# A change to a kernel

A Trainium2 kernel in raw Bass. Each change is traced through the code before it is run; then its result is given, and at the end why.

## The inputs

From the reference program:

~~~python
kernel_name = 'mk_lm_tower_d2_tok_ids256_r4_97fa5b'
~~~

The reference program's inputs, by name, type and shape:

~~~text
x: int32 [32, 512]
itok_BS_0_255: int32 [32, 512]
itok_BS_0_511: int32 [32, 512]
itok_BS_0_127: int32 [32, 512]
itok_BS_0_63: int32 [32, 512]
itok_BS_0_3: int32 [32, 512]
L0_tok_E_et: float32 [64, 16]
L0_tok_E_fc: float32 [64, 16]
L0_tok_E_sc: float32 [128, 16]
L0_tok_E_of: float32 [128, 16]
L0_tok_E_tt: float32 [64, 16]
L0_tok_E_rc: float32 [4, 16]
L0_tok_W: float32 [64, 96]
L0_tok_b: float32 [64]
L0_tok_gamma: float32 [64]
L0_tok_beta: float32 [64]
L0_attn_pre_g: float32 [64]
L0_attn_pre_b: float32 [64]
L0_attn_post_g: float32 [64]
L0_attn_post_b: float32 [64]
L0_attn_norm_w: float32 [2, 64]
L0_attn_inproj_w: float32 [2, 512, 64]
L0_attn_conv_w: float32 [2, 256, 1, 4]
L0_attn_conv_b: float32 [2, 256]
L0_attn_xproj_w: float32 [2, 48, 256]
L0_attn_dtproj_w: float32 [2, 256, 16]
L0_attn_dtproj_b: float32 [2, 256]
L0_attn_A_log: float32 [2, 256, 16]
L0_attn_D_param: float32 [2, 256]
L0_attn_outproj_w: float32 [2, 64, 256]
L0_attn_normf_w: float32 [64]
L0_ffn_Wg: float32 [8, 64]
L0_ffn_bg: float32 [8]
L0_ffn_W1: float32 [8, 256, 64]
L0_ffn_b1: float32 [8, 256]
L0_ffn_W2: float32 [8, 64, 256]
L0_ffn_b2: float32 [8, 64]
L1_attn_Wq: float32 [64, 64]
L1_attn_bq: float32 [64]
L1_attn_Wk: float32 [64, 64]
L1_attn_bk: float32 [64]
L1_attn_Wv: float32 [64, 64]
L1_attn_bv: float32 [64]
L1_attn_Wo: float32 [64, 64]
L1_attn_bo: float32 [64]
L1_ffn_gate_w: float32 [64, 16]
L1_ffn_gate_b: float32 [16]
L1_ffn_w1: float32 [16, 64, 128]
L1_ffn_b1: float32 [16, 128]
L1_ffn_w2: float32 [16, 128, 64]
L1_ffn_b2: float32 [16, 64]
L1_ffn_gamma: float32 [64]
L1_ffn_beta: float32 [64]
~~~

## The kernel

This version passes the check below. Parts that the changes do not touch are left out, as marked.

~~~python
from contextlib import ExitStack
import concourse.bass as bass
from concourse import mybir
ALU = mybir.AluOpType
ACT = mybir.ActivationFunctionType
F32 = mybir.dt.float32
BF16 = mybir.dt.bfloat16
I32 = mybir.dt.int32
AX = mybir.AxisListType.X
P = 128
CREDIT = 2
DEEP = 4
EPS = 1e-5
DROPPED = -1e30
def wait_all(eng, passed, *waits):
    for sem, value in waits:
        eng.wait_ge(sem, value)
    eng.sem_inc(passed, 1)
class Steps:
    def __init__(self, eng, sem, base, passed=None):
        self.eng, self.sem, self.base, self.n, self.passed = eng, sem, base, 0, passed
    def then(self, ins):
        ins.then_inc(self.sem, 1)
        self.n += 1
        if self.passed is not None:
            wait_all(self.eng, self.passed, (self.sem, self.base + self.n))
        else:
            self.eng.wait_ge(self.sem, self.base + self.n)
def spread(ap, shape):
    return ap.to_broadcast(shape)
class Net:
    def __init__(self, nc, ctx, t, B, S, D):
        self.nc, self.t, self.B, self.S, self.D = nc, t, B, S, D
        self.T = S // P
        self.H = ctx.enter_context(nc.sbuf_tensor("H", [P, B, self.T, D], F32))
        self.kept_h = nc.dram_tensor("kept_h", [P, B, self.T, D], F32)
        self.ident = ctx.enter_context(nc.sbuf_tensor("ident", [P, P], F32))
        self.used = []
    def semaphore(self, ctx, name):
        sem = ctx.enter_context(self.nc.semaphore(name))
# ... lines 41 to 49 left out
def token_stage(net, X):
    nc, t, B, S, D, T = net.nc, net.t, net.B, net.S, net.D, net.T
    PAIRS = B // 2
    N = 2 * S
    NT = 2 * T
    NK = 4
    IDS_RING = 4
    Z_RING = 3
    KW = t["tok_W"].shape[0]
    SHAPE = [P, NT, D]
    H_STEPS = 3
    with ExitStack() as ctx:
        def sb(name, shape, dt=F32):
            return ctx.enter_context(nc.sbuf_tensor(name, shape, dt))
        def sem(name):
            return net.semaphore(ctx, name)
# ... lines 66 to 71 left out
        pos = sb("pos", [KW, NK, D])
# ... lines 73 to 77 left out
        rest = sb("rest", [P, NK, D])
        vocab = sb("vocab", [P, NK])
        affine = sb("affine", [P, 4, D])
        half = sb("half", [P, NT])
# ... lines 82 to 105 left out
        x_scaled, x_done = sem("x_scaled"), sem("x_done")
# ... lines 107 to 147 left out
        def _(pool):
# ... lines 149 to 163 left out
            def root_h(p):
# ... lines 165 to 170 left out
                nc.gpsimd.tensor_tensor(rstd_h[k][:], rstd_h[k][:], half[:], ALU.pow).then_inc(rstd_h_ready, 1)
            def finish(p):
# ... lines 173 to 176 left out
                nc.gpsimd.tensor_tensor(x, x, vec(3), ALU.add).then_inc(x_done, 1)
# ... lines 178 to 223 left out
        def _(dve):
# ... lines 225 to 264 left out
            def affine_h(p):
# ... lines 266 to 276 left out
                nc.vector.scalar_tensor_tensor(cen[k][:], mean[:].unsqueeze(2).to_broadcast(SHAPE), -1.0 / D, h[k][:],
                                               ALU.mult, ALU.add).then_inc(cen_ready, 1)
# ... lines 279 to 295 left out
        def _(pe):
# ... lines 297 to 304 left out
            for p in range(PAIRS):
# ... lines 306 to 308 left out
                for m in range(NT):
                    for tile in range(NK):
                        for part in range(3):
                            last = nc.tensor.matmul(z[p % Z_RING][:, m, :], hot[p % 2][:, tile, m * P:(m + 1) * P],
# ... lines 313 to 325 stand in the diff
SLOTS = 3
ON_POOL = (0, 4, 8, 12)
def states_in_order(NS):
    return [n for n in range(NS) if n not in ON_POOL] + list(ON_POOL)
def mamba_stage(net, X, layer):
    nc, t, B, S, D, T = net.nc, net.t, net.B, net.S, net.D, net.T
    NC, NS = t["m_A_log"].shape[2:4]
    R = t["m_dtproj_w"].shape[1]
    PART = 2 * NS
    DT0 = 3 * PART
# ... lines 336 to 341 left out
    with ExitStack() as ctx:
        def sb(name, shape, dt=F32):
            return ctx.enter_context(nc.sbuf_tensor(f"m{L}_{name}", shape, dt))
        def sem(name):
            return net.semaphore(ctx, f"m{L}_{name}")
# ... lines 347 to 353 stand in the diff
        conv_b = sb("conv_b", [P, NC])
        w_x = sb("w_x", [P, NC, P])
        w_dt = sb("w_dt", [P, NC * P])
        dt_b = sb("dt_b", [P, NC])
        decay = sb("decay", [P, NC, NS])
        skip = sb("skip", [P, NC])
        w_skip = sb("w_skip", [P, NC, P])
# ... lines 361 to 369 stand in the diff
        raw = sb("raw", [P, 2 * NC, S])
        ug = [sb(f"ug{k}", [P, 2 * NC, S]) for k in range(2)]
        u = [ug[k][:, 0:NC] for k in range(2)]
        gate = [ug[k][:, NC:2 * NC] for k in range(2)]
        dt = [sb(f"dt{k}", [P, NC, S]) for k in range(2)]
# ... lines 375 to 391 stand in the diff
        W0, W1, Cb = bank("W0", S), bank("W1", S), bank("Cb", S)
        Y = bank("Y", NC, S)
# ... lines 394 to 404 stand in the diff
        exact_part_ready, dt_ready, dtu_ready = sem("exact_part_ready"), sem("dt_ready"), sem("dtu_ready")
        b_stored, b_loaded = sem("b_stored"), [sem(f"b_loaded{k}") for k in range(2)]
# ... lines 407 to 409 left out
        yg_ready, out_ready, x_done = sem("yg_ready"), sem("out_ready"), sem("x_done")
        pool_passed, act_passed, sp_passed = sem("pool_passed"), sem("act_passed"), sem("sp_passed")
# ... lines 412 to 424 stand in the diff
        def _(sp):
            sp.dma_start(w_in[:], t["m_in_w"][L]).then_inc(loaded, 16)
            for pair in range(2):
                for copy in range(2):
                    sp.dma_start(w_conv[copy * D:(copy + 1) * D, pair, :],
                                 t["m_conv_w"][L, 3 - 2 * pair - copy].partition_broadcast(D)).then_inc(loaded, 16)
# ... lines 431 to 433 left out
            sp.dma_start(w_dt[DT0:DT0 + R, :], t["m_dtproj_w"][L]).then_inc(loaded, 16)
            sp.dma_start(dt_b[:], t["m_dtproj_b"][L]).then_inc(loaded, 16)
            sp.dma_start(skip[:], t["m_D"][L]).then_inc(loaded, 16)
            sp.dma_start(w_out[:], t["m_out_w"][L]).then_inc(loaded, 16)
            sp.dma_start(decay[:], t["m_A_log"][L]).then_inc(decay_ready, 16)
            def store_rows(r, k):
                wait_all(sp, sp_passed, (hi_ready, r + 1))
                sp.dma_start(b_rows[k].ap(), ssm[DT0 + R:DT0 + R + NS, :]).then_inc(b_stored, 16)
                sp.dma_start(c_rows[k].ap(), ssm[NV:NS, :]).then_inc(b_stored, 16)
            def load_c(r, k):
                wait_all(sp, sp_passed, (b_stored, r * 32 + 32))
                if not (isinstance(r, int) and r == 0):
                    wait_all(sp, sp_passed, (pool_hc_ready, r * NP))
                sp.dma_start(Cs[:], c_rows[k].ap().partition_broadcast(P)).then_inc(c_loaded, 16)
            def load_b(r, k, g):
                if isinstance(r, int) and r == 0 and g < 2:
                    wait_all(sp, sp_passed, (b_stored, 32))
                else:
                    wait_all(sp, sp_passed, (b_stored, r * 32 + 32))
                    wait_all(sp, sp_passed, (dbu_ready, r * NS + (RING + (g - 1) * LOAD)))
                rows_of_b = b_rows[k].ap()[g * LOAD:(g + 1) * LOAD].partition_broadcast(P)
# ... lines 455 to 461 stand in the diff
                        load_c(r, k)
                if more:
                    store_rows(r + 1, 1 - k)
# ... lines 465 to 479 stand in the diff
                nc.gpsimd.tensor_tensor(pos[:], pos[:], ex[:], ALU.subtract).then_inc(exact_part_ready, 1)
            def step_sizes(r, k):
                pool.wait_ge(exact_part_ready, r + 1)
# ... lines 483 to 489 stand in the diff
                nc.gpsimd.tensor_tensor(dtu[:], dt[k][:], u[k], ALU.mult).then_inc(dtu_ready, 1)
                pool.wait_ge(dtu_ready, r + 1)
            def state_input(r, k, n):
# ... lines 493 to 497 left out
                nc.gpsimd.tensor_tensor(dBu[n % RING][:], dtu[:], Bs[g % 2][:, n % LOAD, :].unsqueeze(1).to_broadcast([P, NC, S]),
                                        ALU.mult).then_inc(dbu_ready, 1)
            def times_c(r, n):
# ... lines 501 to 504 left out
                if not (isinstance(r, int) and r == 0 and j < 2):
                    pool.wait_ge(pool_summed, r * NP + (j - 1))
# ... lines 507 to 526 stand in the diff
                    weighted_u(r + 1, 1 - k)
                else:
                    times_c(r, ON_POOL[-1])
            rows(pool, first, body)
        @block.scalar
        def _(act):
            act.wait_ge(decay_ready, 16)
            nc.scalar.activation(decay[:], decay[:], ACT.Exp).then_inc(decay_ready, 1)
# ... lines 535 to 538 left out
            act.wait_ge(pads, 2)
            def row(r):
                return X[:, bass.ds(r, 1)].rearrange("p a t d -> p (a t) d")
# ... lines 542 to 547 stand in the diff
                    last = nc.scalar.activation(xn[:, m], row(r)[:, m].unsqueeze(1).to_broadcast([P, 2, D]), ACT.Identity,
                                                scale=rstd[:, m:m + 1])
                last.then_inc(xn_ready, 1)
            def copy_xT(r):
                act.wait_ge(xT_ps_ready, r + 1)
                act.wait_ge(proj_ready, r * 4)
                nc.scalar.copy(xT[0:D, 2:S + 2], W1[0:D, :])
                nc.scalar.copy(xT[D:2 * D, 3:S + 3], W1[D:2 * D, :]).then_inc(xT_ready, 1)
            def stage(r, pieces):
                act.wait_ge(silu_done, r)
                for j in pieces:
                    act.wait_ge(proj_ready, r * 4 + (j + 1))
                    bias = conv_b[:, j:j + 1] if j < NC else 0.0
                    nc.scalar.activation(raw[:, j, :], (W0, W1)[j % 2][:], ACT.Identity, bias=bias).then_inc(staged, 1)
            def activate(r, k):
                act.wait_ge(staged, r * 4 + 4)
                if not (isinstance(r, int) and r == 0):
                    act.wait_ge(yg_ready, r - 1)
                nc.scalar.activation(ug[k][:], raw[:], ACT.Silu).then_inc(silu_done, 1)
            def high_part(r, k):
                act.wait_ge(ssm_ready, r + 1)
                act.wait_ge(dt_ps_ready, r * 2)
                if not (isinstance(r, int) and r == 0):
                    act.wait_ge(cb_ready, r * NV - NV)
                act.wait_ge(b_stored, r * 32)
# ... lines 573 to 583 stand in the diff
                    act.wait_ge(dt_ready, r)
                    act.wait_ge(lost_ready, r)
                act.wait_ge(dt_ps_ready, r * 2 + (c + 1))
                nc.scalar.activation(ex[:, c, :], W[:], ACT.Abs, bias=dt_b[:, c:c + 1]).then_inc(abs_ready, 1)
                nc.scalar.activation(pos[:, c, :], W[:], ACT.Relu, bias=dt_b[:, c:c + 1]).then_inc(dt_ps_read, 1)
            def softplus_exp(r):
                act.wait_ge(abs_ready, r * 2 + 2)
# ... lines 591 to 602 stand in the diff
                    act.wait_ge(dt_ready, r + 1)
                before = i - SLOTS if i >= SLOTS else max(range(i, NS * NC, SLOTS)) - NS * NC
                act.wait_ge(scan_done, r * (NS * NC) + (SCANS + before + 1))
                nc.scalar.activation(dA[:, i % SLOTS, :], dt[k][:, c, :], ACT.Exp, scale=decay[:, c, n:n + 1]).then_inc(da_ready, 1)
# ... lines 607 to 638 stand in the diff
                        normalise(r + 2)
                    if more and i == MAMBA_SCALAR["softplus1"]:
                        softplus(r + 1, 1)
                    if more and i == MAMBA_SCALAR["softplus_exp"]:
                        softplus_exp(r + 1)
                    if more and i == MAMBA_SCALAR["softplus_one"]:
# ... lines 645 to 650 stand in the diff
                        stage(r + 2, (0,))
                    if norm and i == MAMBA_SCALAR["stage_u1"]:
                        stage(r + 2, (1,))
            rows(act, first, body)
        @block.vector
        def _(dve):
            dve.wait_ge(loaded, 16 * LOADS)
            st = Steps(dve, w_step, 0)
            for k in range(3):
                rows_k = net.ident[0:DT0, k * PART:k * PART + NS]
# ... lines 661 to 670 stand in the diff
            dve.sem_inc(scan_done, SCANS)
            dve.sem_inc(hc_ready, NV)
            def row(r):
                return X[:, bass.ds(r, 1)].rearrange("p a t d -> p (a t) d")
# ... lines 675 to 691 stand in the diff
            def scan(r, n):
                q = r * NS + n
                dve.wait_ge(dbu_ready, q + (RING + 1))
                before = n - RING if n >= RING else n - RING + NS
                row_before = r if n >= RING else r - 1
                if before in ON_POOL:
                    if not (isinstance(r, int) and r == 0 and n < RING):
# ... lines 699 to 701 left out
                for c in range(NC):
                    i = n * NC + c
                    dve.wait_ge(da_ready, q * NC + (c + 1))
                    nc.vector.tensor_tensor_scan(hs[n % RING][:, c, :], dA[:, i % SLOTS, :], dBu[n % RING][:, c, :], 0.0,
                                                 ALU.mult, ALU.add).then_inc(scan_done, 1)
            def times_c(r, n):
# ... lines 708 to 711 left out
                nc.vector.tensor_tensor(hC[place[n] % 2][:], hs[n % RING][:], Cb[:].unsqueeze(1).to_broadcast([P, NC, S]),
# ... lines 713 to 718 left out
            def residual(r):
                dve.wait_ge(out_ready, r + 1)
# ... lines 721 to 732 stand in the diff
                        times_c(r, n - 1)
                    if back and n == 0:
                        times_c(r - 1, NS - 1)
                    if back and n == MAMBA_VECTOR["gate_output"]:
# ... lines 737 to 748 stand in the diff
                    times_c(r, NS - 1)
                    gated(r, k)
                    residual(r)
            rows(dve, first, body)
        @block.tensor
        def _(pe):
# ... lines 755 to 757 left out
            def transpose(r):
                pe.wait_ge(xn_ready, r + 1)
                pe.wait_ge(dt_ps_read, r * NC)
                for m in range(T):
                    last = nc.tensor.transpose(W1[:, m * P:(m + 1) * P], xn[:, m].rearrange("p a d -> p (a d)"), net.ident[:])
                last.then_inc(xT_ps_ready, 1)
            def project_u(r, c):
# ... lines 765 to 767 left out
                for pair in range(2):
                    last = nc.tensor.matmul((W0, W1)[c][:], w_u[:, pair, c * P:(c + 1) * P],
                                            xT[:, 2 - 2 * pair:2 - 2 * pair + S], start=(pair == 0), stop=(pair == 1))
                last.then_inc(proj_ready, 1)
            def project_gate(r):
                pe.wait_ge(staged, r * 4 + 2)
                for c in range(NC):
                    nc.tensor.matmul((W0, W1)[c][:], w_g[c * D:(c + 1) * D, :], xT[c * D:(c + 1) * D, 2 + c:2 + c + S],
                                     start=True, stop=True).then_inc(proj_ready, 1)
            def project_ssm(r, k):
                pe.wait_ge(silu_done, r + 1)
                pe.wait_ge(staged, r * 4 + 4)
# ... lines 780 to 799 stand in the diff
            def skip_path(r, k):
# ... lines 801 to 803 left out
            def sum_state(r, n):
# ... lines 805 to 807 left out
                for c in range(NC):
                    last = nc.tensor.matmul(Y[:, c, :], net.ident[:], hC[place[n] % 2][:, c, :], start=(n == BY_VECTOR[0]),
# ... lines 810 to 817 left out
            def output(r, more):
                pe.wait_ge(yg_ready, r + 1)
                if more:
                    pe.wait_ge(staged, (r + 2) * 4 + 3)
                else:
                    pe.wait_ge(dt_ps_read, B * NC)
                    pe.wait_ge(x_done, r)
                for m in range(T):
                    for c in range(NC):
                        last = nc.tensor.matmul(W0[:, m * D:(m + 1) * D], yg[:, c, m * P:(m + 1) * P], w_out[:, c, :],
                                                start=(c == 0), stop=(c == NC - 1))
                last.then_inc(out_ready, 1)
            def first():
                transpose(0)
                for c in range(NC):
# ... lines 833 to 845 stand in the diff
                    elif more:
                        c_row(r + 1, 1 - k, BY_VECTOR[0])
                    sum_state(r, n)
                    if n - 6 in ON_POOL:
                        sum_pool_state(r, n - 6, 0)
                    if n - 7 in ON_POOL:
                        sum_pool_state(r, n - 7, 1)
                    if n == NS - 1:
                        for c in range(NC):
                            sum_pool_state(r, ON_POOL[-1], c)
                    if n == MAMBA_TENSOR["skip"]:
                        skip_path(r, k)
                    if back and n == MAMBA_TENSOR["output"]:
# ... lines 859 to 866 stand in the diff
                        if norm and n == MAMBA_TENSOR[f"project_u{c}"]:
                            project_u(r + 2, c)
                    if norm and n == MAMBA_TENSOR["project_gate"]:
                        project_gate(r + 2)
                if not more:
                    output(r, False)
            rows(pe, first, body)
def mamba_end_stage(net, X):
    nc, t, B, S, D, T = net.nc, net.t, net.B, net.S, net.D, net.T
    G = 4 if B % 4 == 0 else 2
    GROUPS = B // G
    SHAPE = [P, G * T, D]
    with ExitStack() as ctx:
        def sb(name, shape, dt=F32):
            return ctx.enter_context(nc.sbuf_tensor(f"e_{name}", shape, dt))
        def sem(name):
            return net.semaphore(ctx, f"e_{name}")
        affine = sb("affine", [P, 3, D])
        half = sb("half", [P, G * T])
        total_x, rstd_x = sb("total_x", [P, G * T]), sb("rstd_x", [P, G * T])
        total, rstd = sb("total", [P, G * T]), sb("rstd", [P, G * T])
# ... lines 888 to 892 left out
        sq_x_ready, ssq_ready, rstd_x_ready = sem("sq_x_ready"), sem("ssq_ready"), sem("rstd_x_ready")
        cen_ready, sq_ready, var_ready, rstd_ready = sem("cen_ready"), sem("sq_ready"), sem("var_ready"), sem("rstd_ready")
        w_ready, added, pool_passed = sem("w_ready"), sem("added"), sem("pool_passed")
# ... lines 896 to 915 left out
        def _(pool):
            nc.gpsimd.memset(half[:], -0.5).then_inc(set_up, 1)
            pool.wait_ge(set_up, 1)
            pool.wait_ge(loaded, 48)
            def inverse_root(st, src, dst, ready):
                st.then(nc.gpsimd.tensor_scalar(dst[:], src[:], 1.0 / D, EPS, ALU.mult, ALU.add))
                nc.gpsimd.tensor_tensor(dst[:], dst[:], half[:], ALU.pow).then_inc(ready, 1)
            def one_group(i, k, turn, more):
                st = Steps(pool, pool_step, i * POOL_STEPS + 1, pool_passed)
                if more:
                    wait_all(pool, pool_passed, (ssq_ready, i + 2))
                    inverse_root(st, total_x, rstd_x, rstd_x_ready)
                wait_all(pool, pool_passed, (var_ready, i + 1))
                inverse_root(st, total, rstd, rstd_ready)
                wait_all(pool, pool_passed, (w_ready, i + 1))
                st.then(nc.gpsimd.tensor_tensor(w[:], w[:], vec(1), ALU.mult))
                st.then(nc.gpsimd.tensor_tensor(w[:], w[:], vec(2), ALU.add))
                wait_all(pool, pool_passed, (kept_loaded[k], turn * 16 + 16))
                nc.gpsimd.tensor_tensor(rows(X, i), kept[k][:], w[:], ALU.add).then_inc(added, 1)
            POOL_STEPS = 4
            pool.wait_ge(ssq_ready, 1)
# ... lines 937 to 943 left out
        def _(act):
            def square_x(i):
                nc.scalar.activation(sq_x[:], rows(X, i), ACT.Square).then_inc(sq_x_ready, 1)
            def square(i):
                act.wait_ge(cen_ready, i + 1)
                nc.scalar.activation(sq[:], cen[:], ACT.Square).then_inc(sq_ready, 1)
            square_x(0)
            with act.Fori(0, GROUPS - 1) as i:
                act.wait_ge(ssq_ready, i + 1)
# ... lines 953 to 956 left out
        def _(dve):
            dve.wait_ge(loaded, 48)
            def sum_squares_x(i):
                dve.wait_ge(sq_x_ready, i + 1)
                nc.vector.reduce_sum(total_x[:], sq_x[:], axis=AX).then_inc(ssq_ready, 1)
            def one_group(i, more):
# ... lines 963 to 967 left out
                nc.vector.scalar_tensor_tensor(cen[:], total[:].unsqueeze(2).to_broadcast(SHAPE), -1.0 / D, v[:],
                                               ALU.mult, ALU.add).then_inc(cen_ready, 1)
# ... lines 970 to 972 left out
                dve.wait_ge(sq_ready, i + 1)
                nc.vector.reduce_sum(total[:], sq[:], axis=AX).then_inc(var_ready, 1)
                dve.wait_ge(rstd_ready, i + 1)
# ... lines 976 to 990 left out
def experts_stage(net, name, final_out):
    nc, t, B, S, D, T = net.nc, net.t, net.B, net.S, net.D, net.T
    E = t[f"{name}_gate"].shape[1]
# ... lines 994 to 997 left out
    RING = 4
# ... lines 999 to 1003 left out
    with ExitStack() as ctx:
        def sb(n, shape, dt=F32):
            return ctx.enter_context(nc.sbuf_tensor(f"{name}_{n}", shape, dt))
        def sem(n):
            return net.semaphore(ctx, f"{name}_{n}")
        def bank(n, *shape):
            return ctx.enter_context(nc.psum_tensor(f"{name}_{n}", [P, *shape], F32))
# ... lines 1011 to 1022 left out
        half = sb("half", [P, T])
        total, rstd = sb("total", [P, T]), sb("rstd", [P, T])
# ... lines 1025 to 1034 left out
        parts = sb("parts", [P, T, 3, E], BF16)
# ... lines 1036 to 1048 left out
        var_ready, rstd_ready, xn_ready, x_kept_ready = sem("var_ready"), sem("rstd_ready"), sem("xn_ready"), sem("x_kept_ready")
# ... lines 1050 to 1057 left out
        pool_passed, pe_passed, dve_passed = sem("pool_passed"), sem("pe_passed"), sem("dve_passed")
# ... lines 1059 to 1097 left out
        def _(pool):
# ... lines 1099 to 1130 left out
            def body(r, k, back, more, norm, turn=0):
                if final:
                    keep_x(r, k)
                if norm:
                    inverse_root(r + 2)
                if final and back:
                    store_row(r - 1, 1 - k, turn)
# ... lines 1138 to 1152 left out
        def _(act):
# ... lines 1154 to 1160 left out
            def copy_xT(r, k):
# ... lines 1162 to 1184 left out
            def body(r, k, back, more, norm):
                for i in range(Q):
                    relu(r, i)
                    if back and i == EXPERT_SCALAR["yT"]:
                        copy_yT(r - 1)
                    if more and i == EXPERT_SCALAR["exp"]:
                        weigh(r + 1)
                    if more and i == EXPERT_SCALAR["combT"]:
                        copy_combT(r + 1, 1 - k)
                    if more and i == EXPERT_SCALAR["xT"]:
                        copy_xT(r + 1, 1 - k)
                if not more:
                    copy_yT(r)
            rows(act, first, body)
        @block.vector
        def _(dve):
# ... lines 1201 to 1227 left out
            def normalise(r, k):
# ... lines 1229 to 1312 left out
            def body(r, k, back, more, norm):
                for i in range(Q):
                    if more and i == EXPERT_VECTOR["find_best"]:
                        find_best(r + 1)
                    if more and i == EXPERT_VECTOR["find_rest"]:
                        find_rest(r + 1)
                    if more and i == EXPERT_VECTOR["find_second"]:
                        find_second(r + 1)
                    if more and i == EXPERT_VECTOR["softmax"]:
                        softmax(r + 1)
                    if more and i == EXPERT_VECTOR["split"]:
                        split(r + 1)
                    if norm and i == EXPERT_VECTOR["centre"]:
                        centre(r + 2)
                    if norm and i == EXPERT_VECTOR["variance"]:
                        variance(r + 2)
                    if norm and i == EXPERT_VECTOR["normalise"]:
                        normalise(r + 2, k)
                    if back and i == EXPERT_VECTOR["take"]:
                        take(r - 1, 1 - k)
                    if back and final and i == EXPERT_VECTOR["centre_out"]:
                        centre_out(r - 1)
                    if back and final and i == EXPERT_VECTOR["variance_out"]:
                        variance_out(r - 1)
                    ahead = i + LEAD
                    if ahead % PER == 0 and ahead < Q:
                        scale_x(r, k, ahead // PER)
                    elif ahead % PER == 0 and more:
                        scale_x(r + 1, 1 - k, (ahead - Q) // PER)
                if not more:
                    take(r, k)
                    if final:
                        centre_out(r)
                        variance_out(r)
            rows(dve, first, body)
        @block.tensor
        def _(pe):
# ... lines 1350 to 1418 left out
            def body(r, k, back, more, norm):
                for i in range(Q):
                    up(r, i)
                    if i % 2 == 1:
                        for j in (i - LAG - 1, i - LAG):
                            if j >= 0:
                                down(r, j)
                            elif back:
                                down(r - 1, j + Q)
                    if more and i == EXPERT_TENSOR["gates"]:
                        find_gates(r + 1, 1 - k)
                    if back and i == EXPERT_TENSOR["turn_y"]:
                        turn_y(r - 1, 1 - k, r + 2 if more else B)
                    if more and i == EXPERT_TENSOR["turn_weights"]:
                        turn_weights(r + 1)
                    ahead = i + LEAD
                    if ahead % PER == 0 and ahead < Q:
                        spread(r, k, ahead // PER)
                    elif ahead % PER == 0 and more:
                        spread(r + 1, 1 - k, (ahead - Q) // PER)
                    if norm and i == EXPERT_TENSOR["turn_x"]:
                        turn_x(r + 2, k)
                if not more:
                    for i in range(Q - LAG, Q):
                        down(r, i)
                    turn_y(r, k, B)
            rows(pe, first, body)
def attention_stage(net):
    nc, t, B, S, D, T = net.nc, net.t, net.B, net.S, net.D, net.T
# ... lines 1448 to 1450 left out
    with ExitStack() as ctx:
        def sb(n, shape, dt=F32):
            return ctx.enter_context(nc.sbuf_tensor(f"a_{n}", shape, dt))
        def sem(n):
            return net.semaphore(ctx, f"a_{n}")
        def bank(n):
            return ctx.enter_context(nc.psum_tensor(f"a_{n}", [P, S], F32))
# ... lines 1458 to 1464 left out
        half = sb("half", [P, T])
        total, rstd = sb("total", [P, T]), sb("rstd", [P, T])
# ... lines 1467 to 1472 left out
        mx, bias = sb("mx", [P, T]), sb("bias", [P, T])
# ... lines 1474 to 1484 left out
        var_ready, rstd_ready, xn_ready = sem("var_ready"), sem("rstd_ready"), sem("xn_ready")
# ... lines 1486 to 1490 left out
        pool_passed, pe_passed = sem("pool_passed"), sem("pe_passed")
# ... lines 1492 to 1540 left out
        def _(act):
# ... lines 1542 to 1545 left out
            def copy_xT(r):
# ... lines 1547 to 1588 left out
        def _(dve):
# ... lines 1590 to 1612 left out
            def normalise(r):
# ... lines 1614 to 1746 left out
def tower(nc, t, out):
    B, S, D = out.shape
    with ExitStack() as ctx:
        net = Net(nc, ctx, t, B, S, D)
# ... lines 1751 to 1763 left out
def lay_out(i):
# ... lines 1765 to 1773 left out
    D = W.shape[0]
    tables = [("et", 0, 0, 0), ("fc", 0, 16, 64), ("sc", 1, 0, 0), ("of", 2, 0, 0), ("tt", 3, 0, 0), ("rc", 3, 16, 64)]
    E = np.zeros((33, 4, P), np.float32)
# ... lines 1777 to 1791 left out
    NC = E2 // 2 // P
# ... lines 1793 to 1795 left out
    R, NS = a["L0_attn_dtproj_w"].shape[2], a["L0_attn_A_log"].shape[2]
# ... lines 1797 to 1805 left out
    def experts(name, w1, b1, w2, b2, gate, gate_b):
        E, H, D = w1.shape
# ... lines 1808 to 1826 left out
def kernel(**inputs):
# ... lines 1828 to 1833 left out
    B, S = inputs["x"].shape
    D = inputs["L0_tok_W"].shape[0]
# ... lines 1836 to 1838 left out
~~~

## The check

Each version is built for the chip and then run in the instruction-level simulator with its race detector on. The run must end, and the outputs must be finite and agree with the reference within bounds. A version can fail by a data race, a semaphore race, a deadlock, NaN or inf, wrong values, a read of memory that it has not written, or a refusal by the build. The simulator fills memory that was never written with NaN and refuses most reads of bytes that still belong to an earlier tile.

## Change 1, to the kernel above

~~~diff
--- before.py
+++ after.py
@@ -313,13 +313,12 @@
                                                     table[:, tile, part, :], start=(tile == 0 and part == 0),
                                                     stop=(tile == NK - 1 and part == 2))
                 last.then_inc(z_ready, 1)
-MAMBA_VECTOR = {"sum_squares": 1, "gate_output": 2, "residual": 5, "remainder": 6, "low_part": 8, "rounding_loss": 10}
-MAMBA_SCALAR = {"squares": 1, "stage_gate": 1, "activate": 8, "high_part": 13, "normalise": 14, "middle_part": 15,
-                "softplus0": 17, "softplus1": 18, "softplus_exp": 19, "softplus_one": 21, "copy_xT": 22, "softplus_log": 24,
-                "stage_u0": 26, "stage_u1": 29}
-MAMBA_POOL = {"inverse_rms": 6}
-MAMBA_TENSOR = {"output": 1, "project_ssm": 3, "project_dt": 5, "skip": 7, "transpose": 7, "project_u0": 9, "project_u1": 11,
-                "project_gate": 13}
+MAMBA_VECTOR = {"gate_output": 2, "residual": 5, "sum_squares": 9, "rounding_loss": 11}
+MAMBA_SCALAR = {"stage_gate": 1, "activate": 7, "high_part": 12, "normalise": 13, "middle_part": 14, "squares": 15,
+                "softplus0": 16, "low_part": 17, "softplus1": 19, "softplus_exp": 20, "softplus_one": 21,
+                "softplus_log": 23, "copy_xT": 24, "stage_u0": 27, "stage_u1": 30}
+MAMBA_TENSOR = {"output": 1, "project_ssm": 3, "take_high": 6, "project_dt0": 6, "take_middle": 7, "project_dt1": 9, "skip": 5,
+                "transpose": 9, "project_u0": 10, "project_u1": 13, "project_gate": 14}
 RING = 8
 POOL_LAG = 5
 LOAD = 2
@@ -347,7 +346,6 @@
         def bank(name, *shape):
             return ctx.enter_context(nc.psum_tensor(f"m{L}_{name}", [P, *shape], F32))
         w_in = sb("w_in", [P, 2 * NC * P])
-        w_conv = sb("w_conv", [P, 2, NC * P])
         w_norm = sb("w_norm", [P, 1])
         w_u = sb("w_u", [P, 2, NC * P])
         w_g = sb("w_g", [P, P])
@@ -361,9 +359,11 @@
         w_out = sb("w_out", [P, NC, D])
         pick = sb("pick", [DT0, NS, P], BF16)
         pick_row = sb("pick_row", [DT0, NS])
-        half = sb("half", [P, T])
+        minus_high, minus_both = sb("minus_high", [DT0, DT0], BF16), sb("minus_both", [DT0, DT0], BF16)
+        eps = sb("eps", [P, 1])
         sq = sb("sq", [P, T, D])
         ssq = sb("ssq", [P, T])
+        log_var = sb("log_var", [P, T])
         rstd = sb("rstd", [P, T])
         xn = sb("xn", [P, T, 2, D])
         xT = sb("xT", [P, S + 3])
@@ -375,17 +375,17 @@
         dtu = sb("dtu", [P, NC, S])
         parts = [sb(f"parts{k}", [DT0, S], BF16) for k in range(2)]
         ssm = sb("ssm", [P, S])
-        rest = sb("rest", [DT0, S])
-        mid = sb("mid", [DT0, S], BF16)
         pos = sb("pos", [P, NC, S])
         ex = sb("ex", [P, NC, S])
         one_ex = sb("one_ex", [P, NC, S])
+        log_ex = sb("log_ex", [P, NC, S])
         Bs = [sb(f"Bs{k}", [P, LOAD, S]) for k in range(2)]
         Cs = sb("Cs", [P, NP, S])
         c_rows = [nc.dram_tensor(f"m{L}_c_rows{k}", [NP, S], F32) for k in range(2)]
         b_rows = [nc.dram_tensor(f"m{L}_b_rows{k}", [NS, S], F32) for k in range(2)]
         dBu = [sb(f"dBu{k}", [P, NC, S]) for k in range(RING)]
         hs = [sb(f"hs{k}", [P, NC, S]) for k in range(RING)]
+        w_conv = hs[RING - 1][:, :, 0:NC * P]
         hC = [sb(f"hC{k}", [P, NC, S]) for k in range(2)]
         hC_pool = [sb(f"hC_pool{k}", [P, NC, S]) for k in range(2)]
         yg = sb("yg", [P, NC, S])
@@ -394,11 +394,11 @@
         dA = bank("dA", SLOTS, S)
         loaded, pads, w_step, weights_ready = sem("loaded"), sem("pads"), sem("w_step"), sem("weights_ready")
         decay_ready = sem("decay_ready")
-        sq_ready, ssq_ready, var_eps, rstd_ready = sem("sq_ready"), sem("ssq_ready"), sem("var_eps"), sem("rstd_ready")
+        sq_ready, ssq_ready, log_var_ready, rstd_ready = sem("sq_ready"), sem("ssq_ready"), sem("log_var_ready"), sem("rstd_ready")
         xn_ready, xT_ps_ready, xT_ready = sem("xn_ready"), sem("xT_ps_ready"), sem("xT_ready")
         proj_ready, staged, silu_done, ssm_ready = sem("proj_ready"), sem("staged"), sem("silu_done"), sem("ssm_ready")
-        hi_ready, rest_ready, mid_ready = sem("hi_ready"), sem("rest_ready"), sem("mid_ready")
-        mid_tmp, lo_ready = sem("mid_tmp"), sem("lo_ready")
+        hi_ready, high_taken, mid_ready = sem("hi_ready"), sem("high_taken"), sem("mid_ready")
+        middle_taken, lo_ready = sem("middle_taken"), sem("lo_ready")
         dt_ps_ready, dt_ps_read = sem("dt_ps_ready"), sem("dt_ps_read")
         abs_ready, ex_ready, one_ex_ready = sem("abs_ready"), sem("ex_ready"), sem("one_ex_ready")
         log_ready, lost_ready = sem("log_ready"), sem("lost_ready")
@@ -412,13 +412,13 @@
         block = ctx.enter_context(nc.Block())
         def rows(eng, first, body):
             first()
-            body(0, 0, False, True, True)
+            body(0, 0, False, True, True, True)
             with eng.Fori(0, B // 2 - 2) as i:
                 for k in range(2):
-                    body(i * 2 + (k + 1), 1 - k, True, True, True)
-            body(B - 3, 1, True, True, True)
-            body(B - 2, 0, True, True, False)
-            body(B - 1, 1, True, False, False)
+                    body(i * 2 + (k + 1), 1 - k, True, True, True, True)
+            body(B - 3, 1, True, True, True, False)
+            body(B - 2, 0, True, True, False, False)
+            body(B - 1, 1, True, False, False, False)
         LOADS = 12
         SCANS = NC * RING
         @block.sync
@@ -455,7 +455,7 @@
                 sp.dma_start(Bs[g % 2][:], rows_of_b).then_inc(b_loaded[g % 2], 16)
             def first():
                 store_rows(0, 0)
-            def body(r, k, back, more, norm):
+            def body(r, k, back, more, norm, far):
                 for g in range(GROUPS):
                     load_b(r, k, g)
                     if g == 1:
@@ -465,15 +465,10 @@
             rows(sp, first, body)
         @block.gpsimd
         def _(pool):
-            nc.gpsimd.memset(half[:], -0.5).then_inc(pads, 1)
+            nc.gpsimd.memset(eps[:], EPS).then_inc(pads, 1)
             nc.gpsimd.memset(xT[:], 0.0).then_inc(pads, 1)
             pool.wait_ge(pads, 2)
             pool.sem_inc(dbu_ready, RING)
-            def inverse_rms(r):
-                wait_all(pool, pool_passed, (ssq_ready, r + 1))
-                nc.gpsimd.tensor_scalar(rstd[:], ssq[:], 1.0 / D, EPS, ALU.mult, ALU.add).then_inc(var_eps, 1)
-                pool.wait_ge(var_eps, r + 1)
-                nc.gpsimd.tensor_tensor(rstd[:], rstd[:], half[:], ALU.pow).then_inc(rstd_ready, 1)
             def exact_part(r):
                 pool.wait_ge(lost_ready, r + 1)
                 pool.wait_ge(dt_ps_read, r * 2 + 2)
@@ -483,7 +478,7 @@
                 pool.wait_ge(log_ready, r + 1)
                 if not (isinstance(r, int) and r == 0):
                     pool.wait_ge(da_ready, (r * NS - NS) * NC)
-                nc.gpsimd.tensor_tensor(dt[k][:], pos[:], one_ex[:], ALU.add).then_inc(dt_ready, 1)
+                nc.gpsimd.tensor_tensor(dt[k][:], pos[:], log_ex[:], ALU.add).then_inc(dt_ready, 1)
             def weighted_u(r, k):
                 pool.wait_ge(dt_ready, r + 1)
                 pool.wait_ge(silu_done, r + 1)
@@ -507,20 +502,16 @@
                 nc.gpsimd.tensor_tensor(hC_pool[j % 2][:], hs[n % RING][:], Cs[:, j, :].unsqueeze(1).to_broadcast([P, NC, S]),
                                         ALU.mult).then_inc(pool_hc_ready, 1)
             def first():
-                inverse_rms(0)
-                inverse_rms(1)
                 exact_part(0)
                 step_sizes(0, 0)
                 weighted_u(0, 0)
-            def body(r, k, back, more, norm):
+            def body(r, k, back, more, norm, far):
                 for n in range(NS):
                     state_input(r, k, n)
                     if n - POOL_LAG in ON_POOL:
                         times_c(r, n - POOL_LAG)
                     if back and n - POOL_LAG + NS in ON_POOL:
                         times_c(r - 1, n - POOL_LAG + NS)
-                    if norm and n == MAMBA_POOL["inverse_rms"]:
-                        inverse_rms(r + 2)
                 if more:
                     exact_part(r + 1)
                     step_sizes(r + 1, 1 - k)
@@ -542,6 +533,13 @@
             def squares(r):
                 wait_all(act, act_passed, (ssq_ready, r))
                 nc.scalar.activation(sq[:], row(r), ACT.Square).then_inc(sq_ready, 1)
+            def inverse_rms(r):
+                wait_all(act, act_passed, (ssq_ready, r + 1))
+                if not (isinstance(r, int) and r == 0):
+                    wait_all(act, act_passed, (rstd_ready, r), (xn_ready, r))
+                nc.scalar.activation(log_var[:], ssq[:], ACT.Ln, bias=eps[:, 0:1], scale=1.0 / D).then_inc(log_var_ready, 1)
+                act.wait_ge(log_var_ready, r + 1)
+                nc.scalar.activation(rstd[:], log_var[:], ACT.Exp, scale=-0.5).then_inc(rstd_ready, 1)
             def normalise(r):
                 wait_all(act, act_passed, (rstd_ready, r + 1), (xT_ps_ready, r))
                 for m in range(T):
@@ -573,11 +571,13 @@
                 nc.scalar.copy(ssm[:], W1[:])
                 nc.scalar.copy(parts[k][:], W1[0:DT0, :]).then_inc(hi_ready, 1)
             def middle_part(r, k):
-                m, lo = slice(PART, 2 * PART), slice(2 * PART, 3 * PART)
-                act.wait_ge(rest_ready, r + 1)
-                nc.scalar.copy(parts[k][m, :], rest[m, :]).then_inc(mid_ready, 1)
-                act.wait_ge(lo_ready, r)
-                nc.scalar.copy(mid[lo, :], rest[lo, :]).then_inc(mid_tmp, 1)
+                m = slice(PART, 2 * PART)
+                act.wait_ge(high_taken, r + 1)
+                nc.scalar.copy(parts[k][m, :], W1[m, :]).then_inc(mid_ready, 1)
+            def low_part(r, k):
+                lo = slice(2 * PART, 3 * PART)
+                act.wait_ge(middle_taken, r + 1)
+                nc.scalar.copy(parts[k][lo, :], W1[lo, :]).then_inc(lo_ready, 1)
             def softplus(r, c):
                 W = (W0, W1)[c]
                 if c == 0:
@@ -591,12 +591,13 @@
                 nc.scalar.activation(ex[:], ex[:], ACT.Exp, scale=-1.0).then_inc(ex_ready, 1)
             def softplus_one(r):
                 act.wait_ge(ex_ready, r + 1)
-                act.wait_ge(dt_ready, r)
+                act.wait_ge(log_ready, r)
+                act.wait_ge(lost_ready, r)
                 nc.scalar.add(one_ex[:], ex[:], 1.0).then_inc(one_ex_ready, 1)
             def softplus_log(r):
                 act.wait_ge(one_ex_ready, r + 1)
-                act.wait_ge(lost_ready, r + 1)
-                nc.scalar.activation(one_ex[:], one_ex[:], ACT.Ln).then_inc(log_ready, 1)
+                act.wait_ge(dt_ready, r)
+                nc.scalar.activation(log_ex[:], one_ex[:], ACT.Ln).then_inc(log_ready, 1)
             def decays(r, k, i):
                 n, c = divmod(i, NC)
                 if i == 0:
@@ -607,32 +608,38 @@
             def first():
                 for r in range(2):
                     squares(r)
+                    inverse_rms(r)
                     normalise(r)
+                squares(2)
                 copy_xT(0)
                 stage(0, range(2 * NC))
                 activate(0, 0)
                 high_part(0, 0)
                 middle_part(0, 0)
+                low_part(0, 0)
                 softplus(0, 0)
                 softplus(0, 1)
                 softplus_exp(0)
                 softplus_one(0)
                 softplus_log(0)
+                inverse_rms(2)
                 copy_xT(1)
                 stage(1, range(NC))
-            def body(r, k, back, more, norm):
+            def body(r, k, back, more, norm, far):
                 for i in range(NS * NC):
                     decays(r, k, i)
                     if more and i == MAMBA_SCALAR["stage_gate"]:
                         stage(r + 1, range(NC, 2 * NC))
                     if more and i == MAMBA_SCALAR["activate"]:
                         activate(r + 1, 1 - k)
-                    if norm and i == MAMBA_SCALAR["squares"]:
-                        squares(r + 2)
+                    if far and i == MAMBA_SCALAR["squares"]:
+                        squares(r + 3)
                     if more and i == MAMBA_SCALAR["high_part"]:
                         high_part(r + 1, 1 - k)
                     if more and i == MAMBA_SCALAR["middle_part"]:
                         middle_part(r + 1, 1 - k)
+                    if more and i == MAMBA_SCALAR["low_part"]:
+                        low_part(r + 1, 1 - k)
                     if more and i == MAMBA_SCALAR["softplus0"]:
                         softplus(r + 1, 0)
                     if norm and i == MAMBA_SCALAR["normalise"]:
@@ -645,6 +652,8 @@
                         softplus_one(r + 1)
                     if more and i == MAMBA_SCALAR["softplus_log"]:
                         softplus_log(r + 1)
+                    if far and i == MAMBA_SCALAR["softplus_log"]:
+                        inverse_rms(r + 3)
                     if norm and i == MAMBA_SCALAR["copy_xT"]:
                         copy_xT(r + 2)
                     if norm and i == MAMBA_SCALAR["stage_u0"]:
@@ -661,10 +670,13 @@
                 st.then(nc.vector.tensor_copy(pick_row[:], rows_k) if k == 0
                         else nc.vector.tensor_tensor(pick_row[:], pick_row[:], rows_k, ALU.add))
             st.then(nc.vector.tensor_copy(pick[:], pick_row[:].unsqueeze(2).to_broadcast([DT0, NS, P])))
+            st.then(nc.vector.tensor_scalar(minus_high[:], net.ident[0:DT0, 0:DT0], -1.0, None, ALU.mult))
+            st.then(nc.vector.tensor_copy(minus_both[:], minus_high[:]))
+            st.then(nc.vector.tensor_tensor(minus_both[:, 2 * PART:], minus_high[:, 2 * PART:], minus_high[:, PART:2 * PART], ALU.add))
             st.then(nc.vector.tensor_scalar(w_in[:], w_in[:], w_norm[:, 0:1], None, ALU.mult))
             for c in range(NC):
                 st.then(nc.vector.tensor_scalar(w_skip[:, c, :], net.ident[:], skip[:, c:c + 1], None, ALU.mult))
-            st.then(nc.vector.tensor_tensor(w_u[:], w_conv[:], w_in[:, 0:NC * P].unsqueeze(1).to_broadcast([P, 2, NC * P]),
+            st.then(nc.vector.tensor_tensor(w_u[:], w_conv, w_in[:, 0:NC * P].unsqueeze(1).to_broadcast([P, 2, NC * P]),
                                             ALU.mult))
             st.then(nc.vector.tensor_copy(w_g[0:D], w_in[0:D, NC * P:(NC + 1) * P]))
             nc.vector.tensor_copy(w_g[D:2 * D], w_in[D:2 * D, (NC + 1) * P:2 * NC * P]).then_inc(weights_ready, 1)
@@ -675,17 +687,8 @@
             def sum_squares(r):
                 dve.wait_ge(sq_ready, r + 1)
                 if not (isinstance(r, int) and r == 0):
-                    dve.wait_ge(rstd_ready, r)
+                    dve.wait_ge(log_var_ready, r)
                 nc.vector.reduce_sum(ssq[:], sq[:], axis=AX).then_inc(ssq_ready, 1)
-            def remainder(r, k):
-                dve.wait_ge(hi_ready, r + 1)
-                dve.wait_ge(mid_ready, r)
-                dve.wait_ge(lo_ready, r)
-                nc.vector.tensor_tensor(rest[:], W1[0:DT0, :], parts[k][:], ALU.subtract).then_inc(rest_ready, 1)
-            def low_part(r, k):
-                lo = slice(2 * PART, 3 * PART)
-                dve.wait_ge(mid_tmp, r + 1)
-                nc.vector.tensor_tensor(parts[k][lo, :], rest[lo, :], mid[lo, :], ALU.subtract).then_inc(lo_ready, 1)
             def rounding_loss(r):
                 dve.wait_ge(one_ex_ready, r + 1)
                 nc.vector.scalar_tensor_tensor(ex[:], one_ex[:], -1.0, ex[:], ALU.add, ALU.subtract).then_inc(lost_ready, 1)
@@ -721,12 +724,10 @@
                 nc.vector.tensor_tensor(row(r), row(r), W0[:, 0:T * D].rearrange("p (t d) -> p t d", d=D),
                                         ALU.add).then_inc(x_done, 1)
             def first():
-                sum_squares(0)
-                sum_squares(1)
-                remainder(0, 0)
-                low_part(0, 0)
+                for r in range(3):
+                    sum_squares(r)
                 rounding_loss(0)
-            def body(r, k, back, more, norm):
+            def body(r, k, back, more, norm, far):
                 for n in range(NS):
                     scan(r, n)
                     if n and n - 1 not in ON_POOL:
@@ -737,12 +738,8 @@
                         gated(r - 1, 1 - k)
                     if back and n == MAMBA_VECTOR["residual"]:
                         residual(r - 1)
-                    if norm and n == MAMBA_VECTOR["sum_squares"]:
-                        sum_squares(r + 2)
-                    if more and n == MAMBA_VECTOR["remainder"]:
-                        remainder(r + 1, 1 - k)
-                    if more and n == MAMBA_VECTOR["low_part"]:
-                        low_part(r + 1, 1 - k)
+                    if far and n == MAMBA_VECTOR["sum_squares"]:
+                        sum_squares(r + 3)
                     if more and n == MAMBA_VECTOR["rounding_loss"]:
                         rounding_loss(r + 1)
                 if not more:
@@ -780,20 +777,27 @@
                 for c in range(NC):
                     last = nc.tensor.matmul(W1[:], w_x[:, c, :], u[k][:, c, :], start=(c == 0), stop=(c == NC - 1))
                 last.then_inc(ssm_ready, 1)
-            def project_dt(r):
+            def take_high(r, k):
                 pe.wait_ge(hi_ready, r + 1)
-                pe.wait_ge(staged, r * 4 + 3)
-                if not (isinstance(r, int) and r == 0):
-                    pe.wait_ge(x_done, r - 1)
-                for c in range(NC):
-                    if c == 1:
-                        pe.wait_ge(rest_ready, r + 1)
-                    nc.tensor.matmul((W0, W1)[c][:], w_dt[DT0:DT0 + R, c * P:(c + 1) * P], ssm[DT0:DT0 + R, :],
-                                     start=True, stop=True).then_inc(dt_ps_ready, 1)
+                nc.tensor.matmul(W1[0:DT0, :], net.ident[0:DT0, 0:DT0], ssm[0:DT0, :], start=True, stop=False)
+                nc.tensor.matmul(W1[0:DT0, :], minus_high[:], parts[k][:], start=False, stop=True).then_inc(high_taken, 1)
+            def take_middle(r, k):
+                pe.wait_ge(mid_ready, r + 1)
+                nc.tensor.matmul(W1[0:DT0, :], net.ident[0:DT0, 0:DT0], ssm[0:DT0, :], start=True, stop=False)
+                nc.tensor.matmul(W1[0:DT0, :], minus_both[:], parts[k][:], start=False, stop=True).then_inc(middle_taken, 1)
+            def project_dt(r, c):
+                if c == 0:
+                    pe.wait_ge(hi_ready, r + 1)
+                    pe.wait_ge(staged, r * 4 + 3)
+                    if not (isinstance(r, int) and r == 0):
+                        pe.wait_ge(x_done, r - 1)
+                else:
+                    pe.wait_ge(lo_ready, r + 1)
+                nc.tensor.matmul((W0, W1)[c][:], w_dt[DT0:DT0 + R, c * P:(c + 1) * P], ssm[DT0:DT0 + R, :],
+                                 start=True, stop=True).then_inc(dt_ps_ready, 1)
             def c_row(r, k, n):
                 j = r * NV + place[n]
                 if place[n] == 0:
-                    pe.wait_ge(mid_ready, r + 1)
                     pe.wait_ge(lo_ready, r + 1)
                 pe.wait_ge(hc_ready, j + NV)
                 nc.tensor.matmul(Cb[:], pick[:, place[n], :], parts[k][:], start=True, stop=True).then_inc(cb_ready, 1)
@@ -833,13 +837,16 @@
                     project_u(0, c)
                 project_gate(0)
                 project_ssm(0, 0)
-                project_dt(0)
+                project_dt(0, 0)
+                take_high(0, 0)
+                take_middle(0, 0)
+                project_dt(0, 1)
                 transpose(1)
                 for c in range(NC):
                     project_u(1, c)
                 project_gate(1)
                 c_row(0, 0, BY_VECTOR[0])
-            def body(r, k, back, more, norm):
+            def body(r, k, back, more, norm, far):
                 for n in BY_VECTOR:
                     if n != BY_VECTOR[-1]:
                         c_row(r, k, BY_VECTOR[place[n] + 1])
@@ -859,8 +866,14 @@
                         output(r - 1, more)
                     if more and n == MAMBA_TENSOR["project_ssm"]:
                         project_ssm(r + 1, 1 - k)
-                    if more and n == MAMBA_TENSOR["project_dt"]:
-                        project_dt(r + 1)
+                    if more and n == MAMBA_TENSOR["take_high"]:
+                        take_high(r + 1, 1 - k)
+                    if more and n == MAMBA_TENSOR["project_dt0"]:
+                        project_dt(r + 1, 0)
+                    if more and n == MAMBA_TENSOR["take_middle"]:
+                        take_middle(r + 1, 1 - k)
+                    if more and n == MAMBA_TENSOR["project_dt1"]:
+                        project_dt(r + 1, 1)
                     if norm and n == MAMBA_TENSOR["transpose"]:
                         transpose(r + 2)
                     for c in range(NC):
~~~

### Trace

1. Hunks in the diff's order.
 - Schedule tables: ACT hooks `middle_part` 14, `low_part` 17, `softplus0` 16, `softplus1` 19; PE hooks `take_high` 6, `project_dt0` 6, `take_middle` 7, `project_dt1` 9, `skip` 5. `MAMBA_POOL` is gone.
 - Buffers: `w_conv` becomes a view of `hs[RING - 1]`. New are `minus_high`, `minus_both`, `eps`, `log_var`, `log_ex`. Gone are `half`, `rest`, `mid`.
 - Semaphores: `log_var_ready`, `high_taken`, `middle_taken` are new; `var_eps`, `rest_ready`, `mid_tmp` are gone.
 - `rows` gains the flag `far`.
 - Pool: `inverse_rms` leaves, and `step_sizes` reads `log_ex`.
 - ACT: gains `inverse_rms` and `low_part`; `middle_part` reads W1; the log goes to `log_ex`; squares run three rows ahead.
 - DVE: builds the minus matrices; `remainder` and `low_part` leave.
 - PE: `take_high` and `take_middle` write W1[0:96]; `project_dt` is split by c.

2. `w_conv = hs[RING - 1][:, :, 0:NC * P]`: are the weights overwritten before use? `w_u` reads them through `st.then`, after `loaded` reaches 16 * LOADS. The first write of `hs[7]` is scan n=7 on the same DVE stream, behind the Steps wait. Closed. Space shrinks or stays about level: `w_conv`, `rest` and `mid` leave against `log_ex` and small tiles.

3. Values of the split. With NS=16, PART=32 and DT0=96, `take_high` gives ssm - high on 96 rows. Column m of `minus_both` in 64..95 is -e_m - e_(m-32), so `take_middle` gives ssm - high - mid there, because rows 64..95 of `parts` still hold the high part and rows 32..63 hold the middle. `low_part` stores the rest. The arithmetic is right. The operands are SBUF inputs with a PSUM output, both fp32 or both bf16 within one matmul, and each group opens with start=True. The Trainium skill states that `first_mm` clears the written bits for the bank and quadrants written. Legal.

4. W1 ordering. ACT reads W1, then `hi_ready`; PE writes, then `high_taken`; ACT reads, then `mid_ready`; PE writes, then `middle_taken`; ACT reads, then `lo_ready`; `project_dt(r, 1)` waits `lo_ready`. No overlap of engines on the bank. Next, `ssm[:]` is rewritten only after `dt_ps_ready` r*2, whose last increment follows `take_middle` on PE; matmuls complete in program order by the Trainium skill's TensorE page. Closed.

5. Norm path. In `first`, squares(0), sum_squares(0), inverse_rms(0) and normalise(0) chain at `ssq_ready` 1, `log_var_ready` 1 and `rstd_ready` 1. Row 1 needs `ssq_ready` 2, and `sum_squares(1)` needs `log_var_ready` 1: met. squares(2) needs `ssq_ready` 2, and `inverse_rms(2)` needs `ssq_ready` 3, which the third trip of DVE's loop gives. `eps` is written before `act.wait_ge(pads, 2)` passes. With `far`, the rows are 3 up to B-1 at r = B-4; r = B-3 passes False. In body(r), ACT squares(r+3) at i=15, DVE sums after scan 9 (i=18, 19), and ACT waits for the sum at i=23. Closed.

6. Softplus buffers. `one_ex` is rewritten after `log_ready` r and `lost_ready` r, covering both readers of the previous row. `log_ex` is rewritten after `dt_ready` r, covering Pool's add. `rounding_loss` still reads `one_ex` unspoiled by the log. Closed.

7. Prologue of the dt path. PE runs `project_dt(0, 0)`, `take_high`, `take_middle`, `project_dt(0, 1)`; ACT runs high, middle, low, `softplus(0, 0)`, `softplus(0, 1)`. `project_dt(0, 0)` needs `hi_ready` 1, the middle needs `high_taken` 1, the low part needs `middle_taken` 1, and PE's last needs `lo_ready` 1. No scan is involved, so `first` completes.

8. Body(0) has new cross-engine waits inside the scan loop. Can ACT's `middle_part(1, 1)` obtain `high_taken` 2? ACT calls it at i=14, after `decays(r, k, i)` with i=14 and before i=15. So `da_ready` can stand at 15 at most.
 PE calls `take_high(1, 1)` in its trip n=6, behind `c_row(r, k, BY_VECTOR[place[n] + 1])`, which is state 7, and behind `sum_state(0, 6)`. The vector states run 1, 2, 3, 5, 6, 7, 9, ..., so place[7]=5. `pe.wait_ge(hc_ready, j + NV)` asks for 5 + NV. `dve.sem_inc(hc_ready, NV)` gave NV, so five products are needed: 1, 2, 3, 5 and 6. The increment in DVE's `times_c` and the wait in `sum_state` are left out, but `sum_state` reads the state-6 product in `hC[place[n] % 2]`, so it needs that product too.

9. When does DVE make product 6? Its body runs `scan(r, n)` and then `times_c(r, n - 1)`, so product 6 follows both halves of scan 7. That scan waits `dve.wait_ge(da_ready, q * NC + (c + 1))`: for q=7 and c=1 this is 16. Only `decays` with i=15 brings `da_ready` to 16. Might the three dA slots let ACT run ahead? No: ACT is one instruction stream and stands in `act.wait_ge(high_taken, r + 1)` before decay 15.
 The cycle is: ACT waits for `high_taken` 2; PE waits for product 6 before `take_high`; DVE waits for decay 15 before product 6; decay 15 stands behind ACT's wait. No other instruction increments `high_taken`.

10. Does the old schedule have the same shape? There `middle_part` at 15 waited for `rest_ready`, made by DVE at n=6 after scan 6, which needs `da_ready` 14. `project_dt` in PE trip 5 needed product 5, made after the same scan. Those had slack, so the model of the loops agrees with the passing version.

11. Remaining hooks. `high_part` at 12 needs `project_ssm` in PE trip 3; product 3 follows scan 4 (decay 9): met. `low_part` at 17 needs PE trip 7; product 7 follows scan 8, decay 17, already issued: just met. `softplus0` at 16 needs trip 6, decay 15: met. `softplus1` at 19 needs `dt_ps_ready` from `project_dt1` in trip 9; product 9 follows scan 10, decay 21, which stands behind i=19. That is a second cycle of the same kind, reached only if the first were absent. `copy_xT` at 24 needs trip 9, decay 21: met. `stage_u0` at 27 needs trip 10, decay 23: met.

12. Weighing. Data flow, precision split, bank handover and row bounds all close. The cycle of steps 8 and 9 does not depend on timing and is met in body(0), after a prologue that completes. The forecast is a hang with ACT stopped after decay 14 of the first row, PE before `take_high(1, 1)` and DVE in the second half of scan 7.

Verdict before the run: it deadlocks (chance of passing: 4 in 100).

### Result

The version deadlocked.

~~~text
DeadlockException: Deadlock detected!
simulate(): machine quiescent with 28 timeline(s) still parked — deadlock:
  Core 0: DVE waits for ACT, ACT waits for PE, PE waits for DVE.
  The program has branches, so an instruction said to be still to come may never run.
  Core 0: DVE is stuck at I-5015 (TensorScalarPtr, kernel.py:708): m0_da_ready (Sem165) is 15 and must be >= 16. ACT I-4052 
~~~

## Trying a fix

Steps 8 and 9 name it: `m0_da_ready` at 15, needing 16, is scan 7's second half behind `middle_part` at 14; the ACT text is cut. It must follow decay 15. Step 11's second cycle is mended too: `project_dt1` joins trip 7, before `softplus1`.

~~~diff
--- before.py
+++ after.py
@@ -315,8 +315,8 @@
                 last.then_inc(z_ready, 1)
 MAMBA_VECTOR = {"gate_output": 2, "residual": 5, "sum_squares": 9, "rounding_loss": 11}
-MAMBA_SCALAR = {"stage_gate": 1, "activate": 7, "high_part": 12, "normalise": 13, "middle_part": 14, "squares": 15,
+MAMBA_SCALAR = {"stage_gate": 1, "activate": 7, "high_part": 12, "normalise": 13, "middle_part": 15, "squares": 15,
                 "softplus0": 16, "low_part": 17, "softplus1": 19, "softplus_exp": 20, "softplus_one": 21,
                 "softplus_log": 23, "copy_xT": 24, "stage_u0": 27, "stage_u1": 30}
-MAMBA_TENSOR = {"output": 1, "project_ssm": 3, "take_high": 6, "project_dt0": 6, "take_middle": 7, "project_dt1": 9, "skip": 5,
+MAMBA_TENSOR = {"output": 1, "project_ssm": 3, "take_high": 6, "project_dt0": 6, "take_middle": 7, "project_dt1": 7, "skip": 5,
                 "transpose": 9, "project_u0": 10, "project_u1": 13, "project_gate": 14}
 RING = 8
~~~

Trip n of PE needs decay 2n + 3: 15 for trip 6, which `middle_part` now follows, and 17 for trip 7, before `low_part` at 17 and `softplus1` at 19. PE waiting in trip 7 for `lo_ready` has already issued the row for state 9, so DVE can feed decays past 17. No buffer or count changes. The remaining risk is a left-out wait, or a race or wrong value that the deadlock hid. Chance of passing: 85 in 100.

The patched version passed the check.

The patched version passed, so the two table moves cure the fault and every new wait stays; it was not run on a chip. Neither move was run alone. "It must follow decay 15" holds only while `take_high` stays in trip 6: in trip 5 it would need decay 13. The formula 2n + 3 rests on the left-out increment in DVE's `times_c`. PE now waits for `lo_ready` in trip 7, not 9.

## Why change 1 failed

An engine's stream stops at its wait, so no instruction that a wait needs, even through other engines, may stand behind it; the code and the message give this rule. The old tables kept `middle_part` at 15, on a remainder made after scan 6, which needs only decay 13. A chip would hang too: the waits are the program's own, and the Trainium skill's page on debugging hangs lists unsatisfiable semaphore waits as a cause.

The trace in hindsight. The forecast of a deadlock was right, and steps 8 and 9 decided it. Step 8 leaned on the left-out increment in DVE's `times_c` and on the left-out definition of `place`; the results agree with its reading. Step 11's second cycle was never reached in a run; the patched version removes it as well, with `"project_dt1": 7` needing product 7 and decay 17, before `"softplus1": 19`. Step 11 skipped `stage_u1`: its hook at 30 needs trip 13, product 13 and decay 29, which is met. The passing run supports the data-flow closings of steps 2 to 6, since the patch changes hook tables alone.

To carry over. When a change adds or moves a wait in hand-scheduled engine streams, follow what its producer needs back through the other engines, and check that the waiting engine issues its own share of it before the wait. Here that share is the last decay, reached through PE trip, DVE product and scan.
